# A change to a kernel

A Trainium2 kernel in raw Bass. Each change is traced through the code before it is run; then its result is given, and at the end why.

## The inputs

The reference program's inputs, by name, type and shape:

~~~text
L0_attn_x: float32 [8, 256, 128]
L0_attn_w_qkv: float32 [384, 128]
L0_attn_w_out: float32 [128, 128]
L0_ffn_w_gate_w: float32 [128, 8]
L0_ffn_w_gate_b: float32 [8]
L0_ffn_W1: float32 [8, 128, 32]
L0_ffn_b1: float32 [8, 32]
L0_ffn_W2: float32 [8, 32, 128]
L0_ffn_b2: float32 [8, 128]
L1_attn_w_kv_down: float32 [128, 128]
L1_attn_w_kv_up: float32 [128, 2048]
L1_attn_w_q: float32 [128, 1024]
L1_attn_w_out: float32 [1024, 128]
L1_ffn_w_in: float32 [512, 128]
L1_ffn_w_out: float32 [128, 256]
L1_ffn_w1: float32 [512, 128]
L1_ffn_w2: float32 [8, 128, 256]
L1_ffn_wg: float32 [2, 128]
L1_ffn_we: float32 [8, 128]
L1_ffn_gb: float32 [2]
L1_ffn_eb: float32 [8]
~~~

## The kernel

This version passes the check below. Parts that the changes do not touch are left out, as marked.

~~~python
from contextlib import ExitStack
import concourse.bass as bass
from concourse import mybir
F32 = mybir.dt.float32
F32R = mybir.dt.float32r
BF16 = mybir.dt.bfloat16
ALU = mybir.AluOpType
ACT = mybir.ActivationFunctionType
AX_X = mybir.AxisListType.X
B, S, D = 8, 256, 128
C = S // 128
NT = B * C
# ... lines 13 to 15 left out
K_TOP = S // 2
NH, HD = 16, 64
NP = NH // 2
# ... lines 19 to 23 left out
CHUNK = sum(CUTS.values()) // NT
PARTS = (slice(0, 2), slice(2, 6), slice(6, NT))
NK = B * NP
UW = D + 1
# ... lines 28 to 34 stand in the diff
GATE_LINKS = sum(GATE_PARTS)
def build(nc, x_in, wqkv0, wout0, wgate0, bgate0, w1_0, b1_0, w2_0, b2_0, wcut, wgate1, bgate1, wdt_in, wraw_in,
          c_ident, c_identb, c_causal, c_maskneg, c_expand, c_rows, c_desc, out):
    with ExitStack() as ctx:
# ... lines 39 to 42 left out
        X = sb("X", [128, NT, D])
# ... lines 44 to 49 left out
        w2a = sb("w2a", [128, 2, D])
# ... lines 51 to 53 left out
        at, parts = 0, {}
        for name, cols in CUTS.items():
            parts[name] = (whi[:, at:at + cols], wlo[:, at:at + cols])
            at += cols
# ... lines 58 to 60 left out
        fold = sb("fold", [128, 1 + NP])
        A_hi, A_lo, N_hi, N_lo = (sb(n, [128, NH * D], F32R) for n in ("A_hi", "A_lo", "N_hi", "N_lo"))
        kvT = sb("kvT", [128, 2, NP, D])
# ... lines 64 to 66 left out
        ident = sb("ident", [128, 128])
# ... lines 68 to 75 left out
        mv = sb("mv", [128, NT, 2])
        veps = sb("veps", [128, NT])
        rstd = sb("rstd", [128, NT])
        neghalf = sb("neghalf", [128, NT])
        rstd3 = rstd[:, :, None]
        shift = sb("shift", [128, NT])
        xn = sb("xn", [128, C, D])
        xn2 = sb("xn2", [128, C, D])
        xT = sb("xT", [128, S])
        oT = sb("oT", [128, S])
# ... lines 86 to 101 left out
        rank = [sb(f"rank{i}", [B * E, S]) for i in range(2)]
        top8 = sb("top8", [B * E, 8])
        selb = sb("selb", [B * E, S], BF16)
        self32 = sb("self32", [128, S])
        hs = early[:, 0:B * 2 * S].rearrange("p (b n t) -> p b n t", b=B, n=2)
        hm = mid[:, 0:4 * S].rearrange("p (r n t) -> p r n t", r=2, n=2)
        b2b = mid[:, 4 * S:4 * S + B * D].rearrange("p (b d) -> p b d", b=B)
        x2_hi, x2_lo = sb("x2_hi", [128, B, S], F32R), sb("x2_lo", [128, B, S], F32R)
# ... lines 110 to 115 stand in the diff
        wk_raw, wv_raw = wraw[:, 0, :], wraw[:, 1, :]
        wq_raw, wo_raw = (wraw[:, n, :].rearrange("p (k a) -> p k a", k=NP) for n in (2, 3))
        warm = sb("warm", [1, 1])
        pT = sb("pT", [128, 2, 3 * S])
# ... lines 120 to 126 left out
        sums = mid[:, :].rearrange("p (c a) -> p c a", c=C)
        acc4 = sums[:, :, 0:512].rearrange("p c (e d) -> p c e d", e=4)
        acc2 = sums[:, :, 512:768].rearrange("p c (e d) -> p c e d", e=2)
        acc1 = sums[:, :, 768:896]
        PS = ctx.enter_context(nc.psum_tensor("PS", [128, 8, 512], F32))
        PSf = PS[:, :, :].rearrange("p k c -> p (k c)")
        Y = PS[:, 5:7, 0:C * UW].rearrange("p h (c d) -> p h c d", c=C)
        block = ctx.enter_context(nc.Block())
        names = """ld_x0 ld_x1 ld_x2 ld_w0 ld_wa ld_w1 ld_w2 ld_st0 ld_st1 ones w_split w_hi out_done
# ... lines 136 to 142 stand in the diff
            s5g_vec s5g_d s5g_e
            f_ha f_hb f_th f_th2 f_g f_ghi f_glo f_sh f_ex f_pr f_ad f_s1 f_y f_r1""".split()
        s = {n: sem(n) for n in names}
        apart_regs = []
# ... lines 147 to 185 left out
        def chunks(eng, stages):
            for p in range(NT + 10):
                for lag, stage in stages:
                    k = p - lag
                    if 0 <= k < NT:
                        stage(k, k % C, k // C)
# ... lines 192 to 197 left out
        def a_steps(eng, stages, first=-2, last=NK + 12):
            for i in range(first, last):
                for stage in stages:
                    stage(i)
# ... lines 202 to 220 left out
        def _(sp):
            for n, T in enumerate(PARTS):
                sp.dma_start(X[:, T, :], x_in[:, T, :]).then_inc(s[f"ld_x{n}"], 16)
# ... lines 224 to 241 left out
            with sp.Fori(0, B) as b:
                sp.wait_ge(s["f_y"], b + 1)
                sp.dma_start(out[:, b, :, :], X[:, :, :].rearrange("p (b c) d -> p b c d", c=C)[:, b, :, :]).then_inc(s["out_done"], 16)
            sp.wait_ge(s["out_done"], 16 * B)
        Xb = X[:, :, :].rearrange("p (b c) d -> p b c d", c=C)
# ... lines 247 to 255 left out
        def _(pool):
# ... lines 257 to 263 left out
            def root(stage, n, T=slice(0, C)):
                pool.wait_ge(s[stage + "_va"], n)
                pool.tensor_tensor(rstd[:, T], veps[:, T], neghalf[:, T], ALU.pow).then_inc(s[stage + "_rs"], 1)
            def key_values(k, c, b):
# ... lines 268 to 274 left out
                pool.tensor_tensor(slot.rearrange("p (e h d) -> p e h d", e=LD + 1, h=LH),
                                   v9[:, c, :, :][:, :, :, None].broadcast_to([128, LD + 1, LH, LD]),
                                   qk[:, c, D:2 * D].rearrange("p (h d) -> p h d", h=LH)[:, None, :, :].broadcast_to([128, LD + 1, LH, LD]),
                                   ALU.mult).then_inc(s["s1_kv"], 1)
            def cut_low(k, c, b):
                pool.wait_ge(s["w_hi"], k + 1)
                pool.tensor_tensor(wloc[:, k, :], wstage[:, c, :], whic[:, k, :].bitcast(F32), ALU.subtract).then_inc(s["w_split"], 1)
            def fold_out(k, c, b):
                if k == 6:
# ... lines 284 to 287 left out
                    pool.tensor_tensor(wdt[:], wdt[:], fold[:, 0:1].broadcast_to([128, D]), ALU.subtract).then_inc(s["m_fold"], 1)
                if k in (8, 10, 12, 14):
                    p = slice(k - 8, k - 6)
                    pool.wait_ge(s["m_fc"], 1)
                    pool.tensor_tensor(wq_raw[:, p], wq_raw[:, p], fold[:, 1 + p.start:1 + p.stop, None].broadcast_to([128, 2, D]),
                                       ALU.subtract).then_inc(s["m_fold"], 1)
            def shift0(part):
                T = PARTS[part]
                pool.tensor_scalar(shift[:, T], mv[:, T, 0], -1.0, None, ALU.mult).then_inc(s["s1_ms"], 1)
                pool.wait_ge(s["s1_ms"], part)
                pool.wait_ge(s["s1_rs"], part + 1)
                pool.tensor_tensor(shift[:, T], shift[:, T], rstd[:, T], ALU.mult).then_inc(s["s1_sn"], 1)
            def last_root(k, c, b):
# ... lines 301 to 306 left out
            def root1(k, c, b):
                if k == NT - 1:
                    pool.wait_ge(s["s1_va15"], 1)
                    pool.tensor_tensor(rstd[:, k:], veps[:, k:], neghalf[:, k:], ALU.pow).then_inc(s["s1_rs15"], 1)
                if k == NT - 1 or c == 0 and k < NT - 2:
                    return
                T = slice(k - c, k + 1)
                pool.wait_ge(s["s1_mv"], k + 1)
                pool.tensor_scalar(veps[:, T], mv[:, T, 1], LN_EPS, None, ALU.add).then_inc(s["s1_rs2"], 1)
                pool.tensor_scalar(shift[:, T], mv[:, T, 0], -1.0, None, ALU.mult).then_inc(s["s1_rs2"], 1)
                pool.wait_ge(s["s1_rs2"], 3 * b + 2)
# ... lines 318 to 324 stand in the diff
                hi, lo = made_tiles(i)
                pool.tensor_tensor(lo, made32[:, i % 2], hi.bitcast(F32), ALU.subtract).then_inc(s["m_lo"], 1)
            pool.wait_ge(s["ld_w1"], 16 * 12)
            pool.wait_ge(s["s2_rt"], C)
            for i in range(2):
                made_low(i)
            pool.memset(b2b, 0.0).then_inc(s["s3_b2"], 1)
            pool.wait_ge(s["s3_b2"], 1)
            pool.tensor_tensor(b2b[0:B * E], b2a[:, None, :].broadcast_to([B * E, B, D]), rows[:, :, None].broadcast_to([B * E, B, D]),
                               ALU.mult).then_inc(s["s3_b2"], 1)
# ... lines 335 to 338 left out
            root("s3", 1, slice(C, 2 * C))
            def causal_zeros(i):
# ... lines 341 to 343 left out
                for blk in (pT[:, i % 2, 0:2 * S].rearrange("k (h q) -> k h q", h=2)[:, :, 0:128],
                            pT[:, i % 2, 2 * S:3 * S].rearrange("k (h q) -> k h q", h=2)):
# ... lines 346 to 348 left out
            def choose(i):
                work, b = next_slot(i)
                if work == "spread" and b >= 2:
                    pool.wait_ge(s["s3_ms"], b - 1)
                    pool.wait_ge(s["s3_g"], b + 1)
                    pool.tensor_tensor(hm[:, b % 2], hm[:, b % 2], hs[:, b], ALU.mult).then_inc(s["s3_hm"], 1)
            def root3(i):
                if i % NP == 0 and 0 < i <= NK:
# ... lines 357 to 363 stand in the diff
                    pool.wait_ge(s["f_pr"], 2 * n + 2)
                    pool.tensor_tensor(acc4[:, c], prod[:, c, 0:4, :], prod[:, c, 4:8, :], ALU.add).then_inc(s["f_ad"], 1)
                    pool.wait_ge(s["f_ad"], 2 * n + 1)
                    pool.tensor_tensor(acc2[:, c], acc4[:, c, 0:2, :], acc4[:, c, 2:4, :], ALU.add).then_inc(s["f_ad"], 1)
# ... lines 368 to 370 left out
                    pool.tensor_tensor(acc1[:, c], acc2[:, c, 0, :], acc2[:, c, 1, :], ALU.add).then_inc(s["f_s1"], 1)
# ... lines 372 to 374 left out
        def _(act):
            def turned_output(k, c, b):
# ... lines 377 to 379 left out
                act.copy(oT[:, 128 * c:128 * c + 128], PS[:, 6, 128:256]).then_inc(s["s1_oTs"], 1)
            def turned_tokens(k, c, b):
                act.wait_ge(s["s1_xT"], k + 1)
                if from_(k, 2):
                    act.wait_ge(s["s1_qkv"], k - 1)
                act.copy(xT[:, 128 * c:128 * c + 128], PS[:, 6, 0:128]).then_inc(s["s1_xTs"], 1)
            def exponentials(k, c, b):
                act.wait_ge(s["s1_qkv"], k + 1)
                act.activation(neg[:], PS[:, 7, 0:2 * D], ACT.Relu, scale=-1.0).then_inc(s["s1_rel"], 1)
                if from_(k, 2):
                    act.wait_ge(s["s1_kv"], k - 1)
                act.copy(v9[:, c, 0:LD, :], PS[:, 7, 2 * D:3 * D].rearrange("p (h e) -> p e h", h=LH)).then_inc(s["s1_vs"], 1)
# ... lines 392 to 394 left out
                act.activation(ex[:, c, :], neg[:], ACT.Exp, scale=-1.0).then_inc(s["s1_exp"], 1)
            def cut_high(k, c, b):
                act.wait_ge(s[f"ld_st{c}"], 16 * (b + 1))
                act.copy(whic[:, k, :], wstage[:, c, :]).then_inc(s["w_hi"], 1)
            act.wait_ge(s["ones"], 1)
            act.activation(warm[:], ones[0:1, 0:1], ACT.Exp)
            def keys_values(i):
                act.wait_ge(s["m_kv"], i + 1)
                act.activation(kvT[:, i // 2, 4 * (i % 2):4 * (i % 2) + 4, :], PS[:, KEYS_BANKS[i], :].rearrange("p (k a) -> p k a", k=4),
                               ACT.Copy, scale=1.0 if i // 2 else float(HD) ** -0.5).then_inc(s["m_kvs"], 1)
            def first_keys(k, c, b):
                if k == NT - 1:
                    keys_values(0)
                    keys_values(1)
            def apply1a(k, c, b):
# ... lines 410 to 414 left out
                act.wait_ge(s["s1_xT"], k - 1)
                act.activation(xn[:, c, :], X[:, k, :], ACT.Identity, bias=shift[:, k:k + 1], scale=rstd[:, k:k + 1]).then_inc(s["s1_xna"], 1)
            def apply1b(k, c, b):
                if k == NT - 1 or c == 0 and k < NT - 2:
# ... lines 419 to 436 stand in the diff
                    last = act.activation(hs[:, b, half, :], PS[:, b % 2, S * half:S * half + S], ACT.Gelu, bias=b1a[:, half:half + 1])
                last.then_inc(s["s3_g"], 1)
            def made_high(i):
                act.wait_ge(s["m_p"], i + 1)
# ... lines 441 to 443 left out
                act.copy(made32[:, i % 2], ps).then_inc(s["m_32"], 1)
                act.copy(made_tiles(i)[0], ps).then_inc(s["m_hi"], 1)
# ... lines 446 to 448 left out
            keys_values(2)
            keys_values(3)
# ... lines 451 to 454 left out
            for i in range(2, 8):
                gelu(i)
                made_high(i)
            act.activation(warm[:], ones[0:1, 0:1], ACT.Exp)
# ... lines 459 to 464 stand in the diff
                k = i + 2
                if not 0 <= k < NK:
                    return
                act.wait_ge(s["a_q"], k + 1)
                if k >= RING:
                    act.wait_ge(s["a_st"], k - RING + 1)
                act.copy(q_hi[:, k % RING], PS[:, 0, :].rearrange("p (h t) -> p h t", h=2)).then_inc(s["a_qh"], 1)
            def exps(i):
# ... lines 473 to 477 left out
                act.activation(pT[:, i % 2, :], PSf[:, 3 * 512:3 * 512 + 3 * S], ACT.Exp).then_inc(s["a_exp"], 1)
            def maxima(i):
# ... lines 480 to 484 left out
                for c in range(C):
                    for h in range(2):
                        row = 32 * (2 * c + h)
                        last = act.copy(q_hi[0:1, k % RING, h, 128 * c:128 * c + 128], PS[row:row + 1, 1, 0:128])
                last.then_inc(s["a_mc"], 1)
            def keep_values(i):
# ... lines 491 to 496 left out
                act.copy(u129[:, g // 2 % RING, g % 2, :, 0:D], PS[:, 7, :].rearrange("p (h d) -> p h d", h=4)).then_inc(s["a_us"], 1)
            def turned3(b):
# ... lines 499 to 501 left out
                act.copy(xT[:], PS[:, 7, 0:S]).then_inc(s["a3_xs"], 1)
                act.copy(x3_hi[:, b, :], PS[:, 7, 0:S]).then_inc(s["a3_hi"], 1)
            def logits3(b):
# ... lines 505 to 507 left out
                act.copy(gcb[:, b, :, 0:2], lg[:, :, 0:2]).then_inc(s["a3_lgs"], 1)
            def slot(i):
                work, b = next_slot(i)
                if work == "spread" and b >= 2:
                    act.wait_ge(s["s3_m"], b + 1)
                    act.wait_ge(s["s3_o"], b - 1)
                    act.copy(hm[:, b % 2], PS[:, 7, :].rearrange("p (n t) -> p n t", n=2)).then_inc(s["s3_ms"], 1)
# ... lines 515 to 523 left out
            def tanh(b, par):
# ... lines 525 to 527 left out
                act.activation(th, PS[:, 0:2, :].rearrange("p n (m t) -> p (n m) t", m=2), ACT.Tanh, scale=0.5).then_inc(s["f_th"], 1)
            def hidden_high(b, par):
# ... lines 530 to 532 left out
                act.copy(hT_hi[:, par], hg).then_inc(s["f_ghi"], 1)
# ... lines 534 to 559 left out
        def _(v):
            def statistics(k):
                return v.bn_stats(stats[:, k, :], X[:, k, :])
            def moments1(part):
# ... lines 564 to 573 left out
                v.tensor_scalar(veps[:, T], mv[:, T, 1], LN_EPS, None, ALU.add).then_inc(s["s1_va"], 1)
            def moments(b, link, start, stage, at=0):
# ... lines 576 to 581 left out
                v.tensor_scalar(veps[:, at:at + C], mv[:, at:at + C, 1], LN_EPS, None, ALU.add).then_inc(s[stage + "_va"], 1)
# ... lines 583 to 589 left out
            def apply1(k, c, b):
                if k == 0:
                    v.wait_ge(s["s1_rs"], 1)
                if k < 2:
                    v.tensor_scalar(xn[:, c, :], X[:, k, :], mv[:, k, 0:1], rstd3[:, k, :],
                                    ALU.subtract, ALU.mult).then_inc(s["s1_xn"], 1)
                if k in (1, 3):
                    moments1(1 + k // 2)
            def features(k, c, b):
                if from_(k, 2):
                    v.wait_ge(s["s1_kv"], k - 1)
                    v.wait_ge(s["s1_mul"], k - 1)
                v.wait_ge(s["s1_exp"], k + 1)
                v.scalar_tensor_tensor(out=qk[:, c, :], in0=PS[:, 7, 0:2 * D], scalar=0.0,
                                       in1=ex[:, c, :], op0=ALU.max, op1=ALU.add).then_inc(s["s1_phi"], 1)
            def times_queries(k, c, b):
                v.wait_ge(s["s1_pre"], k + 1)
                v.tensor_tensor(mul.rearrange("p (g e a) -> p g e a", g=3, e=3),
                                PS[:, 3 * c:3 * c + 3, 0:3 * D].rearrange("p g (e a) -> p g e a", e=3),
                                qk[:, c, 0:D][:, None, None, :].broadcast_to([128, 3, 3, D]), ALU.mult).then_inc(s["s1_mul"], 1)
            def sums(k, c, b):
                v.wait_ge(s["s1_mul"], k + 1)
                v.tensor_reduce(den0[:], mul[:, D * LD:].rearrange("p (n d) -> p n d", d=LD), AX_X, ALU.add).then_inc(s["s1_den"], 1)
                v.tensor_reduce(PS[:, 3 * c, 3 * D:4 * D], mul[:, 0:D * LD].rearrange("p (n d) -> p n d", d=LD), AX_X,
                                ALU.add).then_inc(s["s1_num"], 1)
            def guard(k, c, b):
                v.wait_ge(s["s1_den"], 3 * k + 1)
                v.tensor_scalar(den0[:], den0[:], EPS, None, ALU.max).then_inc(s["s1_den"], 1)
            def attention(k, c, b):
# ... lines 619 to 624 left out
                v.tensor_tensor(o0[:, c, :].rearrange("p (h e) -> p e h", h=LH),
                                PS[:, 3 * c, 3 * D:4 * D].rearrange("p (e h) -> p e h", e=LD),
                                den0[:][:, None, :].broadcast_to([128, LD, LH]), ALU.mult).then_inc(s["s1_o"], 1)
            def residual1(k, c, b):
# ... lines 629 to 637 stand in the diff
                if k == NT - 1:
# ... lines 639 to 648 stand in the diff
            wideE = [128, NT, E]
            def over(t):
                return t[:].broadcast_to(wideE)
            descb = desc[:, None, :].broadcast_to(wideE)
            link(v.tensor_tensor(gate[:], LG, bg0[:, None, :].broadcast_to(wideE), ALU.add))
            link(v.tensor_reduce(gm[:], gate[:], AX_X, ALU.max))
            v.tensor_tensor(ga[:], gate[:], over(gm), ALU.subtract).then_inc(s["s2_d"], 1)
            v.wait_ge(s["s2_d"], 1)
            link(v.scalar_tensor_tensor(out=gc[:], in0=ga[:], scalar=0.0, in1=descb, op0=ALU.is_equal, op1=ALU.mult))
            link(v.tensor_reduce(gs[:], gc[:], AX_X, ALU.max))
            link(v.tensor_tensor(gc[:], gc[:], over(gs), ALU.is_equal))
            link(v.scalar_tensor_tensor(out=gd[:], in0=gc[:], scalar=-1e30, in1=ga[:], op0=ALU.mult, op1=ALU.add))
            link(v.tensor_reduce(gm[:], gd[:], AX_X, ALU.max))
            link(v.tensor_tensor(gd[:], gd[:], over(gm), ALU.is_equal))
            link(v.tensor_tensor(gd[:], gd[:], descb, ALU.mult))
# ... lines 664 to 666 left out
            v.tensor_reduce(gs[:], gb_[:], AX_X, ALU.add)
            link(v.tensor_tensor(gc[:], gc[:], gd[:], ALU.add))
            v.reciprocal(gs[:], gs[:])
            link(v.tensor_tensor(gate[:], gb_[:], gc[:], ALU.mult))
            link(v.tensor_tensor(gate[:], gate[:], over(gs), ALU.mult))
            link(v.tensor_reduce(dsum[:], gate[:].rearrange("p (b c) e -> p (c e) b", c=C), AX_X, ALU.add))
            link(v.tensor_scalar(dsum[:], dsum[:], EPS, None, ALU.add))
            link(v.reciprocal(dsum[:], dsum[:]))
            for c in range(C):
                v.scalar_tensor_tensor(out=route[:, c], in0=gate[:].rearrange("p (b c) e -> p c b e", c=C)[:, c], scalar=float(B),
                                       in1=dsum[:, None, E * c:E * c + E].broadcast_to([128, B, E]),
                                       op0=ALU.mult, op1=ALU.mult).then_inc(s["s2_rt"], 1)
            v.wait_ge(s["s2_rT"], 1)
            link(v.tensor_copy(rank[0][:], PS[0:B * E, 2, 0:S]))
# ... lines 681 to 684 left out
            v.tensor_scalar(self32[0:B * E], rank[(K_TOP // 8) % 2][:], 0.0, None, ALU.is_lt).then_inc(s["s2_sel"], 1)
            def choose(b, bank):
                v.wait_ge(s["s3_g"], b + 1)
                v.wait_ge(s["s3_m"], b + 1)
# ... lines 689 to 694 stand in the diff
                link, count = chain(v, "s3_vec")
                moments(b, link, b * 2, "s3", C)
            def apply_s3(b):
                if b >= 1:
                    v.wait_ge(s["s3_xT"], b)
                normalised(b, "s3", b + 1, xn2, 1, C).then_inc(s["s3_xn"], 1)
            def low_tokens(b, bank):
                v.wait_ge(s["s3_hi"], b + 1)
                v.tensor_tensor(x2_lo[:, b, :], PS[:, bank, 0:S], x2_hi[:, b, :].bitcast(F32), ALU.subtract).then_inc(s["s3_lo"], 1)
            choose(0, 3)
# ... lines 705 to 708 left out
            def low_queries(i):
# ... lines 710 to 713 left out
                v.tensor_tensor(q_lo[:, k % RING], PS[:, 0, :].rearrange("p (h t) -> p h t", h=2), q_hi[:, k % RING].bitcast(F32),
                                ALU.subtract).then_inc(s["a_ql"], 1)
            def row_max(i):
# ... lines 717 to 723 left out
                v.tensor_reduce(negm[:, k % 2, 0, :, 0], PS[:, 2, 0:S].rearrange("p (h t) -> p h t", h=2), AX_X, ALU.max,
# ... lines 725 to 743 left out
            def moments3(b):
                link, count = chain(v, "a3_vec")
                v.wait_ge(s["a_yn"], NP * (b + 1))
# ... lines 747 to 751 left out
            def low3(b):
                v.wait_ge(s["a3_hi"], b + 1)
                v.tensor_tensor(x3_lo[:, b, :], PS[:, 7, 0:S], x3_hi[:, b, :].bitcast(F32), ALU.subtract).then_inc(s["a3_lo"], 1)
# ... lines 755 to 775 left out
            def hidden(b, par):
                v.wait_ge(s["f_th"], b + 1)
                v.scalar_tensor_tensor(out=th, in0=th, scalar=1.0, in1=a_ps, op0=ALU.add, op1=ALU.mult).then_inc(s["f_th2"], 1)
            def hidden_gated(b, par):
# ... lines 780 to 783 left out
                v.scalar_tensor_tensor(out=hg, in0=th, scalar=0.5, in1=b_ps, op0=ALU.mult, op1=ALU.mult).then_inc(s["f_g"], 1)
            def hidden_low(b, par):
                v.wait_ge(s["f_ghi"], b + 1)
                v.tensor_tensor(hT_lo[:, par], hg, hT_hi[:, par].bitcast(F32), ALU.subtract).then_inc(s["f_glo"], 1)
            def gate_part(n, part):
# ... lines 789 to 802 left out
                if part == 0:
# ... lines 804 to 807 left out
                    v.tensor_tensor(less[:, :, 0:2], groups[:, :, 0:2], over(top, 2), ALU.subtract).then_inc(s["s5g_d"], 1)
# ... lines 809 to 852 left out
            def weigh(b, c, n):
# ... lines 854 to 857 left out
                v.tensor_tensor(prod[:, c, 4 * n:4 * n + 4, :], PS[:, EXPERT_BANKS[2 * c + n], :].rearrange("p (m d) -> p m d", m=4),
                                gateb[:, b, c, 4 * n:4 * n + 4][:, :, None].broadcast_to([128, 4, D]), ALU.mult).then_inc(s["f_pr"], 1)
            def final(b):
                v.wait_ge(s["f_s1"], C * b + C)
                v.wait_ge(s["f_sh"], b + 1)
                v.tensor_tensor(Xb[:, b, :, :], Xb[:, b, :, :], PS[:, 6, 0:S].rearrange("p (c d) -> p c d", c=C), ALU.add).then_inc(s["f_r1"], 1)
                v.wait_ge(s["f_r1"], b + 1)
                v.tensor_tensor(Xb[:, b, :, :], Xb[:, b, :, :], acc1, ALU.add).then_inc(s["f_y"], 1)
# ... lines 866 to 888 left out
        def _(pe):
            def transposes(bank, src, sem_name):
# ... lines 891 to 893 left out
            def turn_output(k, c, b):
                pe.wait_ge(s["s1_o"], k + 1)
                if k >= 1:
                    pe.wait_ge(s["s1_res"], k)
# ... lines 898 to 901 left out
                pe.transpose(PS[:, 6, 128:256], o0[:, c, :], ident[:]).then_inc(s["s1_oT"], 1)
            def turn_tokens(k, c, b):
# ... lines 904 to 906 left out
                if k >= 5:
                    pe.wait_ge(s["s1_oTs"], k - 4)
                    pe.wait_ge(s["s1_res"], k - 4)
                pe.transpose(PS[:, 6, 0:128], xn[:, c, :], ident[:]).then_inc(s["s1_xT"], 1)
            def project1(k, c, b):
# ... lines 912 to 915 left out
            def project_output(k, c, b):
# ... lines 917 to 920 left out
            def sums_of(k, c, b, g):
                w, dst = slice(3 * D * g, 3 * D * g + 3 * D), PS[:, 3 * c + g, 0:3 * D]
                if c == 0:
                    return pe.matmul(dst, causal[:], kv[:, b % 2, w], start=True, stop=True)
                return pe.matmul(dst, causal[:], kv[:, 2, w], start=False, stop=True, skip_group_check=True)
            def states(k, c, b):
# ... lines 927 to 929 left out
                if k >= 2:
                    pe.wait_ge(s["s1_mul"], k - 1)
                if c == 0 and k >= 8:
                    pe.wait_ge(s["s1_x1s"], k // 2 - 3)
                sums_of(k, c, b, 1)
                sums_of(k, c, b, 2)
            def states0(k, c, b):
                if k >= 2:
                    pe.wait_ge(s["s1_o"], k - 1)
                sums_of(k, c, b, 0).then_inc(s["s1_pre"], 1)
            def carry(k, c, b):
                if c == 1:
                    pe.wait_ge(s["s1_kv"], k)
                    if k >= 2:
                        pe.wait_ge(s["s1_mul"], k - 1)
                    for g in (1, 2, 0):
                        if g == 0 and k >= 2:
                            pe.wait_ge(s["s1_o"], k - 1)
                        pe.matmul(PS[:, 3 * c + g, 0:3 * D], ones[:], kv[:, b % 2, 3 * D * g:3 * D * g + 3 * D],
                                  start=True, stop=False, skip_group_check=True)
# ... lines 950 to 973 stand in the diff
                    pe.wait_ge(s["s1_x1s"], b + 1)
# ... lines 975 to 983 stand in the diff
                w = (wk_raw, wv_raw)[i // 2]
                for t in range(4):
                    o = 128 * (4 * (i % 2) + t)
                    last = pe.matmul(PS[:, KEYS_BANKS[i], 128 * t:128 * t + 128], w[:, o:o + 128], wdt[:], start=True, stop=True)
                last.then_inc(s["m_kv"], 1)
            def first_keys(k, c, b):
                if k == NT - 1:
                    pe.wait_ge(s["ld_w2"], 16 * 5)
                    pe.wait_ge(s["m_fold"], 5)
                    pe.wait_ge(s["s1_phi"], NT)
# ... lines 994 to 1006 stand in the diff
                for half in range(2):
                    last = pe.matmul(PS[:, b % 2, S * half:S * half + S], w1a[:, half, :], x1T[:, b, :], start=True, stop=True)
                last.then_inc(s["s3_h"], 1)
            def multiplied(i):
                pe.wait_ge(s["m_kvs"], 2 if i < 2 else 4)
                if i >= 2:
                    pe.wait_ge(s["m_hi"], i - 1)
                of_n, p0, e = made_part(i)
                h = slice(HD * e, HD * e + HD)
                for t in range(4):
                    w, m = (kvT[h, 1, p0 + t, :], wo_raw[h, p0 + t, :]) if of_n else (wq_raw[h, p0 + t, :], kvT[h, 0, p0 + t, :])
                    last = pe.matmul(PS[:, 7 - e, 128 * t:128 * t + 128], w, m, start=True, stop=True)
                last.then_inc(s["m_p"], 1)
            pe.wait_ge(s["ld_w1"], 16 * 12)
# ... lines 1021 to 1028 stand in the diff
            keep_awake(2, 8)
            for c in range(C):
                pe.wait_ge(s["s2_rt"], c + 1)
                last = pe.transpose(PS[0:B * E, 2, 128 * c:128 * c + 128], route[:, c, :, :].rearrange("p b e -> p (b e)"), ident[:])
# ... lines 1033 to 1036 left out
            keep_awake(5, 12)
            pe.wait_ge(s["w_split"], NT)
            pe.wait_ge(s["s3_b2"], 2)
            pe.wait_ge(s["s2_sel"], 1)
            def spread(b, bank):
# ... lines 1042 to 1061 stand in the diff
            def project(i):
                k = i + 2
                if not 0 <= k < NK:
                    return
                b, p = k // NP, k % NP
                if k >= 1:
                    pe.wait_ge(s["a_ql"], k)
                if p == 0:
                    pe.wait_ge(s["s3_hi"], b + 1)
                    pe.wait_ge(s["s3_lo"], b + 1)
                for h in range(2):
                    w = slice(D * (2 * p + h), D * (2 * p + h) + D)
                    last = mm3(pe, PS[:, 0, S * h:S * h + S], (A_hi[:, w], A_lo[:, w]), (x2_hi[:, b, :], x2_lo[:, b, :]))
                last.then_inc(s["a_q"], 1)
            def scores(i):
# ... lines 1077 to 1079 left out
                b, r = k // NP, k % RING
# ... lines 1081 to 1083 left out
                for bank, c in ((1, 1), (2, 0)):
                    keys = 128 * (c + 1)
                    for h in range(2):
                        pe.matmul(PS[:, bank, keys * h:keys * h + keys], q_hi[:, r, h, 128 * c:128 * c + 128], x2_hi[:, b, 0:keys],
                                  start=(h == 0), stop=False, skip_group_check=True)
                    last = pe.matmul(PS[:, bank, 0:2 * keys].rearrange("p (h t) -> p h t", h=2)[:, :, 128 * c:128 * c + 128], identb[:],
                                     maskneg[:, None, :].broadcast_to([128, 2, 128]), start=False, stop=True, skip_group_check=True)
                last.then_inc(s["a_s"], 1)
            def turn_max(i):
# ... lines 1093 to 1097 left out
                pe.transpose(PS[0:97, 1, 0:128], four, ident[:]).then_inc(s["a_mT"], 1)
# ... lines 1099 to 1111 left out
            def attend(i):
# ... lines 1113 to 1117 left out
                pe.wait_ge(s["a_us"], NP * b + 2 * (p // 2) + 2)
# ... lines 1119 to 1127 left out
            def values(i):
# ... lines 1129 to 1135 left out
                if work == "spread" and n >= 2:
                    pe.wait_ge(s["s3_ms"], n - 1)
# ... lines 1138 to 1167 left out
            def hidden(b, ns):
# ... lines 1169 to 1171 left out
                for n in ns:
                    for m in range(2):
                        o = 512 * (n % 2) + 256 * (n // 2) + 128 * m
                        last = mm3(pe, PS[:, n, S * m:S * m + S], (wh_hi[:, o:o + 128], wh_lo[:, o:o + 128]), x3)
                    if n == 1:
                        last.then_inc(s["f_ha"], 1)
                    if n == 3:
                        last.then_inc(s["f_hb"], 1)
            def beginning(i):
                if i == NK - 1:
# ... lines 1182 to 1187 stand in the diff
            project(-1)
            turn_max(-1)
            slot(-1)
            values(-1)
            a_steps(pe, (project, beginning, scores_t, slot, scores, attend, turn_max, values), first=0, last=NK)
# ... lines 1193 to 1198 left out
            def outputs(b, par):
                pe.wait_ge(s["f_glo"], b + 1)
                for c in range(C):
                    t = slice(128 * c, 128 * c + 128)
                    for n in range(2):
# ... lines 1204 to 1209 left out
                        for m in range(2):
                            w = slice(1024 * m + 512 * n, 1024 * m + 512 * n + 512)
# ... lines 1212 to 1216 left out
                for c in range(C):
                    t = slice(128 * c, 128 * c + 128)
# ... lines 1219 to 1280 left out
~~~

## The check

Each version is built for the chip and then run in the instruction-level simulator with its race detector on. The run must end, and the outputs must be finite and agree with the reference within bounds. A version can fail by a data race, a semaphore race, a deadlock, NaN or inf, wrong values, a read of memory that it has not written, or a refusal by the build. The simulator fills memory that was never written with NaN and refuses most reads of bytes that still belong to an earlier tile.

## Change 1, to the kernel above

~~~diff
--- before.py
+++ after.py
@@ -28,7 +28,8 @@
 RING = 4
 EXPERT_BANKS = (4, 5, 7, 4)
 KEYS_BANKS = (7, 5, 3, 5)
-AWAKE = 9
+LATE = 5
+AWAKE = 10
 GATE = (slice(0, C * (B - 2)), slice(C * (B - 2), NT))
 GATE_STEP = NP * (B - 2) + 4
 GATE_PARTS = (4, 6, 2, 5, 6, 7)
@@ -110,6 +111,9 @@
         q_hi, q_lo = (sb(n, [128, RING, 2, S], F32R) for n in ("q_hi", "q_lo"))
         x1T = sb("x1T", [128, B, S])
         x1n = kvT[:, 1, 0:C, :]
+        bx = x1T
+        def x1n_of(b):
+            return xn if b == B - 1 else x1n
         U = sb("U", [128, RING * C * 4 * UW])
         u129 = U[:, :].rearrange("p (r c h d) -> p r c h d", r=RING, c=C, h=4)
         wraw = U[:, 0:4 * NH * HD].rearrange("p (n a) -> p n a", n=4)
@@ -136,7 +140,7 @@
             s1_va s1_rs s3_va s3_rs s3_res nh s1_ms s1_sn s1_xn s1_xna s1_xn1 s1_x15 s1_va15 s1_rs15 s1_xT s1_xTs s1_qkv s1_rel s1_exp s1_vs s1_phi s1_kv s1_pre s1_mul
             s1_den s1_num s1_o s1_oT s1_oTs s1_pr s1_res s1_stat s1_mv s1_rs2 s1_sh s1_x1T s1_x1s s1_lg s1_vec
             s2_vec s2_d s2_e s2_rt s2_rT s2_sel
-            s3_b2 s3_h s3_g s3_m s3_ms s3_hm s3_o s3_xn s3_xT s3_hi s3_lo s3_vec
+            s3_b2 s3_c s3_cs s3_cx s3_h s3_g s3_m s3_ms s3_hm s3_o s3_xn s3_xT s3_hi s3_lo s3_vec
             m_fc m_fold m_kv m_kvs m_p m_32 m_hi m_lo
             a_q a_qh a_ql a_s a_max a_mT a_mc a_st a_exp a_msk a_y a_rec a_half a_yn a_u a_us
             a3_va a3_rs a3_vec a3_xn a3_xT a3_hi a3_xs a3_lo a3_lg a3_lgs
@@ -318,7 +322,7 @@
                 pool.tensor_tensor(rstd[:, T], veps[:, T], neghalf[:, T], ALU.pow).then_inc(s["s1_rs2"], 1)
                 pool.wait_ge(s["s1_rs2"], 3 * b + 3)
                 pool.tensor_tensor(shift[:, T], shift[:, T], rstd[:, T], ALU.mult).then_inc(s["s1_sh"], 1)
-            chunks(pool, ((7, root1), (2, key_values), (2, cut_low), (2, last_root), (2, fold_out)))
+            chunks(pool, ((2, key_values), (7, root1), (2, cut_low), (2, last_root), (2, fold_out)))
             def made_low(i):
                 pool.wait_ge(s["m_32"], i + 1)
                 pool.wait_ge(s["m_hi"], i + 1)
@@ -357,7 +361,15 @@
                     root("a3", i // NP)
                 if i % NP == 2 and i // NP < B - 1:
                     root("s3", i // NP + 2, slice(C, 2 * C))
-            a_steps(pool, (causal_zeros, choose, root3))
+            def add_constants(i):
+                b, r = i // NP, i % NP
+                if r == 5 and b + 2 < B:
+                    constant(b + 2)
+            def constant(b):
+                pool.wait_ge(s["s3_cs"], b // 2 + 1 if b < B - 1 else 4)
+                pool.tensor_tensor(Xb[:, b], Xb[:, b], bx[:, b, :].rearrange("p (c d) -> p c d", c=C), ALU.add).then_inc(s["s3_cx"], 1)
+            constant(1)
+            a_steps(pool, (causal_zeros, choose, root3, add_constants), first=0)
             def add_experts(b):
                 for c in range(C):
                     n = C * b + c
@@ -419,18 +431,24 @@
                     return
                 act.wait_ge(s["s1_sh"], b + 1)
                 if b >= 1:
-                    act.wait_ge(s["s1_x1T"], b)
+                    act.wait_ge(s["s1_x1T"], min(b, B - 2))
+                if b == B - 1:
+                    act.wait_ge(s["s1_xT"], NT)
                 for j in range(c + 1):
                     n = C * b + j
-                    last = act.activation(x1n[:, j, :], X[:, n, :], ACT.Identity, bias=shift[:, n:n + 1], scale=rstd[:, n:n + 1])
+                    last = act.activation(x1n_of(b)[:, j, :], X[:, n, :], ACT.Identity, bias=shift[:, n:n + 1], scale=rstd[:, n:n + 1])
                 last.then_inc(s["s1_xn1"], 1)
-            def turned1(k, c, b):
-                if c == 0:
-                    return
+            def turned_sequence(b):
                 act.wait_ge(s["s1_x1T"], b + 1)
                 act.copy(x1T[:, b, :].rearrange("p (c t) -> p c t", c=C), PS[:, 1:3, 3 * D:4 * D]).then_inc(s["s1_x1s"], 1)
+            def turned1(k, c, b):
+                if c == 1 and b < LATE:
+                    turned_sequence(b)
+            def turned1_late(k, c, b):
+                if c == 1 and b >= LATE:
+                    turned_sequence(b)
             chunks(act, ((1, turned_tokens), (5, turned_output), (9, turned1), (0, apply1a), (1, exponentials), (8, apply1b), (2, cut_high),
-                         (7, first_keys)))
+                         (8, turned1_late), (4, first_keys)))
             def gelu(b):
                 act.wait_ge(s["s3_h"], b + 1)
                 for half in range(2):
@@ -459,6 +477,11 @@
             def high_tokens(b, bank):
                 act.wait_ge(s["s3_xT"], b + 1)
                 act.copy(x2_hi[:, b, :], PS[:, bank, 0:S]).then_inc(s["s3_hi"], 1)
+            for n in range(3):
+                act.wait_ge(s["s3_c"], n + 1)
+                act.copy(bx[:, 2 * n + 1:2 * n + 3, :], PS[:, n, :].rearrange("p (b t) -> p b t", b=2)).then_inc(s["s3_cs"], 1)
+            act.wait_ge(s["s3_c"], 4)
+            act.copy(bx[:, B - 1, :], PS[:, 6, 0:S]).then_inc(s["s3_cs"], 1)
             high_tokens(0, 4)
             act.wait_ge(s["ones"], 2)
             def high_queries(i):
@@ -629,9 +652,18 @@
                 v.wait_ge(s["s1_pr"], k + 1)
                 v.tensor_tensor(X[:, k, :], X[:, k, :], PS[:, 6, 2 * D:3 * D], ALU.add).then_inc(s["s1_res"], 1)
             def statistics1(k, c, b):
-                v.wait_ge(s["s1_res"], k + 1)
-                statistics(k).then_inc(s["s1_stat"], 1)
+                if k < NT - 3:
+                    v.wait_ge(s["s1_res"], k + 1)
+                    statistics(k).then_inc(s["s1_stat"], 1)
+            def last_statistics(k, c, b):
+                if k >= NT - 3:
+                    v.wait_ge(s["s1_res"], k + 1)
+                    statistics(k).then_inc(s["s1_stat"], 1)
+                    moments_of(k)
             def aggregate1(k, c, b):
+                if k < NT - 3:
+                    moments_of(k)
+            def moments_of(k):
                 v.wait_ge(s["s1_stat"], k + 1)
                 v.bn_aggr(mv[:, k, :], stats[:, k, :]).then_inc(s["s1_mv"], 1)
             def last_tokens(k, c, b):
@@ -639,10 +671,10 @@
                     v.wait_ge(s["s1_mv"], NT)
                     v.tensor_scalar(veps[:, k:], mv[:, k:, 1], LN_EPS, None, ALU.add).then_inc(s["s1_va15"], 1)
                     v.wait_ge(s["s1_rs15"], 1)
-                    v.wait_ge(s["s1_x1T"], B - 1)
-                    v.tensor_scalar(x1n[:, c, :], X[:, k, :], mv[:, k, 0:1], rstd3[:, k, :], ALU.subtract, ALU.mult).then_inc(s["s1_x15"], 1)
-            chunks(v, ((4, times_queries), (4, sums), (6, statistics1), (0, apply1), (4, guard), (6, aggregate1), (2, features), (4, attention),
-                       (5, residual1), (6, last_tokens)))
+                    v.wait_ge(s["s1_xT"], NT)
+                    v.tensor_scalar(xn[:, c, :], X[:, k, :], mv[:, k, 0:1], rstd3[:, k, :], ALU.subtract, ALU.mult).then_inc(s["s1_x15"], 1)
+            chunks(v, ((4, times_queries), (4, sums), (2, features), (6, statistics1), (0, apply1), (4, guard), (6, aggregate1), (4, attention),
+                       (5, residual1), (5, last_statistics), (5, last_tokens)))
             link, _ = chain(v, "s2_vec")
             v.wait_ge(s["s1_lg"], B)
             v.wait_ge(s["ld_w1"], 16 * 12)
@@ -689,6 +721,8 @@
                 v.tensor_tensor(hm[:, b % 2], PS[:, bank, :].rearrange("p (n t) -> p n t", n=2), hs[:, b], ALU.mult).then_inc(s["s3_hm"], 1)
             def residual_s3(b, bank):
                 v.wait_ge(s["s3_o"], b + 1)
+                if b >= 1:
+                    v.wait_ge(s["s3_cx"], b)
                 v.tensor_tensor(Xb[:, b, :, :], Xb[:, b, :, :], PS[:, bank, 0:S].rearrange("p (c d) -> p c d", c=C), ALU.add).then_inc(s["s3_res"], 1)
             def moments_s3(b):
                 v.wait_ge(s["s3_res"], b + 1)
@@ -950,24 +984,12 @@
             def keep_awake(bank, count):
                 for _ in range(count):
                     pe.matmul(PS[:, bank, 0:128], ones[:], ones[:], start=True, stop=True)
+            def awake(k, c, b):
+                if k < 2:
+                    keep_awake(5, 5)
             pe.wait_ge(s["ones"], 1)
             keep_awake(5, AWAKE)
             pe.wait_ge(s["ld_w0"], 16 * 2)
-            def turn1(k, c, b):
-                if c == 0:
-                    return
-                if b == B - 1:
-                    logits1((b - 1,))
-                    keep_awake(0, 6)
-                pe.wait_ge(s["s1_xn1"], b + 1)
-                pe.wait_ge(s["s1_mul"], min(2 * b + 7, NT))
-                if b >= 1:
-                    pe.wait_ge(s["s1_x1s"], b)
-                for j in range(C):
-                    if C * b + j == NT - 1:
-                        pe.wait_ge(s["s1_x15"], 1)
-                    last = pe.transpose(PS[:, 1 + j, 3 * D:4 * D], x1n[:, j, :], ident[:])
-                last.then_inc(s["s1_x1T"], 1)
             def logits1(bs):
                 pe.wait_ge(s["s1_mul"], NT)
                 for b in bs:
@@ -975,9 +997,25 @@
                     for j in range(C):
                         last = pe.matmul(LG[:, C * b + j, :], x1T[:, b, 128 * j:128 * j + 128], wg0[:], start=True, stop=True)
                     last.then_inc(s["s1_lg"], 1)
-            def last_logits(k, c, b):
-                if k == NT - 1:
-                    logits1(range(4))
+            def turn_sequence(b):
+                pe.wait_ge(s["s1_xn1"], b + 1)
+                pe.wait_ge(s["s1_mul"], min(2 * b + 7, NT - 1))
+                if b >= 1:
+                    pe.wait_ge(s["s1_x1s"], b)
+                for j in range(C):
+                    if C * b + j == NT - 1:
+                        pe.wait_ge(s["s1_x15"], 1)
+                    last = pe.transpose(PS[:, 1 + j, 3 * D:4 * D], x1n_of(b)[:, j, :], ident[:])
+                last.then_inc(s["s1_x1T"], 1)
+            def turn1(k, c, b):
+                if c == 1 and b < LATE:
+                    turn_sequence(b)
+            def turn1_late(k, c, b):
+                if c == 0 or b < LATE:
+                    return
+                turn_sequence(b)
+                if b == B - 2:
+                    logits1((b - 1, b))
             def keys_values(i):
                 if i == 3:
                     pe.wait_ge(s["m_kvs"], 2)
@@ -994,13 +1032,13 @@
                     keys_values(0)
                     pe.wait_ge(s["s1_mul"], NT)
                     keys_values(1)
+                    logits1(range(2))
             def project_last(k, c, b):
                 if k == NT - 1:
-                    logits1(range(4, B - 2))
-                    pe.wait_ge(s["s1_o"], NT)
-                    keys_values(2)
-            chunks(pe, ((5, turn_output), (1, turn_tokens), (3, states), (5, project_output), (3, states0), (9, turn1), (1, project1), (2, carry),
-                        (4, first_keys), (4, last_logits), (5, project_last)))
+                    logits1(range(2, LATE))
+                    keep_awake(0, 2)
+            chunks(pe, ((5, turn_output), (1, turn_tokens), (3, states), (5, project_output), (3, states0), (1, project1), (9, turn1), (2, carry),
+                        (1, awake), (4, first_keys), (8, turn1_late), (5, project_last)))
             def hidden0(b):
                 if b >= 2:
                     pe.wait_ge(s["s3_g"], b - 1)
@@ -1021,8 +1059,10 @@
             pe.wait_ge(s["s1_oTs"], NT)
             pe.wait_ge(s["s1_res"], NT)
             logits1((B - 1,))
+            pe.wait_ge(s["s1_o"], NT)
+            keys_values(2)
+            keys_values(3)
             multiplied(0)
-            keys_values(3)
             multiplied(1)
             hidden0(0)
             hidden0(1)
@@ -1042,20 +1082,35 @@
                 for half in range(2):
                     last = pe.matmul(PS[:, bank, S * half:S * half + S], expand[:, b, 128 * half:128 * half + 128], selb[:], start=True, stop=True)
                 last.then_inc(s["s3_m"], 1)
+            def constants(b, bank, at):
+                for c in range(C):
+                    t = slice(128 * c, 128 * c + 128)
+                    last = pe.matmul(PS[:, bank, at + 128 * c:at + 128 * c + 128], self32[:, t], b2b[:, b, :], start=(c == 0 and at == 0),
+                                     stop=False, skip_group_check=True)
+                return last
             def outputs0(b, bank):
                 pe.wait_ge(s["s3_hm"], b + 1)
                 for c in range(C):
                     t = slice(128 * c, 128 * c + 128)
                     for half in range(2):
-                        pe.matmul(PS[:, bank, t], hm[:, b % 2, half, t], w2a[:, half, :], start=(half == 0), stop=False)
-                    last = pe.matmul(PS[:, bank, t], self32[:, t], b2b[:, b, :], start=False, stop=True)
+                        last = pe.matmul(PS[:, bank, t], hm[:, b % 2, half, t], w2a[:, half, :], start=(half == 0 and b > 0), stop=(half == 1),
+                                         skip_group_check=(b == 0))
                 last.then_inc(s["s3_o"], 1)
             def turn_s3(b, bank):
                 pe.wait_ge(s["s3_xn"], b + 1)
                 transposes(bank, xn2, "s3_xT")
             spread(0, 3)
+            constants(0, 5, 0)
+            pe.wait_ge(s["s3_g"], B)
+            constants(1, 0, 0)
+            constants(2, 0, S).then_inc(s["s3_c"], 1)
             outputs0(0, 5)
-            keep_awake(3, 10)
+            for b in range(3, B - 1):
+                last = constants(b, (b - 1) // 2, S * ((b - 1) % 2))
+                if b % 2 == 0:
+                    last.then_inc(s["s3_c"], 1)
+            pe.wait_ge(s["m_hi"], 8)
+            constants(B - 1, 6, 0).then_inc(s["s3_c"], 1)
             turn_s3(0, 4)
             pe.wait_ge(s["s3_lo"], 1)
             pe.wait_ge(s["m_lo"], 8)
@@ -1182,6 +1237,7 @@
                     for name in ("a_ql", "a_mc", "a_max"):
                         pe.wait_ge(s[name], NK)
                     hidden(0, (0, 1))
+            pe.wait_ge(s["s3_cs"], 4)
             project(-2)
             values(-2)
             scores(-1)
~~~

### Trace

1. Inventory of the hunks, in diff order.
- Constants: LATE = 5, AWAKE 10.
- `bx = x1T`; `x1n_of(7)` is `xn`.
- New semaphores s3_c, s3_cs, s3_cx.
- Pool: `key_values` before `root1`; new `constant` adds bx into Xb; `a_steps` starts at 0.
- Act: `apply1b` waits and destination for b=7; `turned1` split at LATE; `first_keys` lag 7→4; four copies from banks 0, 1, 2, 6 into bx.
- Vector: statistics of k=13..15 move to lag 5; `last_tokens` writes xn at lag 5; `features` moves earlier; `residual_s3` waits s3_cx.
- PE: `awake` on bank 5; turns and logits regrouped; `keys_values(2)` later and `(3)` before `multiplied(0)`; bias matmuls leave `outputs0` for `constants` on banks 5, 0, 1, 2, 6; wait s3_cs ≥ 4 before `project(-2)`.

2. `x1n_of`. For b=7, act writes xn[:,0] at k=14 and vector writes xn[:,1] at k=15. Could these overwrite tokens that PE still reads? Both writers wait s1_xT ≥ 16, so all 16 token transposes are complete. PE turns b=7 after s1_xn1 ≥ 8 and s1_x15 ≥ 1. The act wait of min(b, 6) leaves b=7 at 6, which is enough because b=7 no longer touches x1n. For b=6 it is s1_x1T ≥ 6, so turn 5 has read x1n.

3. Banks 1 and 2, columns 384:512. The wait is now `min(2 * b + 7, NT - 1)`. Vector reads banks 0..2 only for even k, and the last is k=14, which s1_mul = 15 marks; k=15 uses banks 3..5. For b=0 PE stands at p=10 with states issued up to k=7, and s1_mul ≥ 7 covers k=6. A middle trip, b=3 (p=16), has states up to 13 and s1_mul ≥ 13 covers k=12. Act's read is guarded by `s1_x1s >= b` before the next turn and by `k // 2 - 3` in `states`: k=14 waits 4. No collision.

4. Deadlock near the end of `chunks`.
- p=19: PE `first_keys` needs phi 16 and mul 16. Vector produces mul 16 at p=19 from pre 16, issued by PE at p=18. Act first does `apply1b(11)`, then `turned1_late(5)`, then `first_keys`.
- That act order needs checking: `turned1_late(5)` waits s1_x1T ≥ 6, which PE gives after `first_keys`. PE `first_keys` issues keys_values(0) and (1) with no m_kvs wait (only i==3 has it), then `logits1(range(2))`, then turn 5 with xn1 ≥ 6. Act then finds m_kv 2. No cycle.
- p=20: PE `turn_output(15)` waits s1_o 16, then act `turned_output(15)`, PE projection, vector `residual1(15)`, statistics, and s1_va15. Vector waits s1_rs15, which pool reaches at p=22 after needing only mv ≥ 15. mv 15 was given at vector p=19.
- p=21: `logits1((5, 6))` needs the act copy of b=6, at act p=21 after `apply1b(13)`.
- p=22..23: act writes b=7, PE turns it and act copies it. The order closes.

5. Counts. Logits run for 0-1, 2-4, 5-6 and 7, giving s1_lg = 8. `statistics1(12)` at p=18 stands before `last_statistics(13)` at p=18, so s1_stat and s1_mv rise in order; k=14 follows at 19 and k=15 at 20.

6. Pool and vector reordering. `key_values(k)` at p=k+2 depends on features at vector p=k+2, whose predecessors `times_queries(k-2)` and sums need PE p=k+1. `root1` of k-5 needs mv from vector p=k+1. Neither needs the other. The qk overwrite still waits s1_mul ≥ k-1.

7. `awake` writes bank 5 at p=1 and 2. The first real user is `carry(1)` at p=3 with start=True. `keep_awake(0, 2)` at p=20 follows the s1_o ≥ 16 wait in `turn_output(15)`, so vector is finished with bank 0's numerators. The LG location is left out; the earlier code also wrote those columns of bank 0 between logits.

8. `keys_values(2)` now follows `logits1((7,))`. Bank 3 is free by s1_o ≥ 16. Its result goes into kvT[:,1,0:4], over x1n; act writes it after m_kv ≥ 3, which follows turn 6 in PE's order of completion. `keys_values(3)` waits m_kvs ≥ 2, so bank 5 has been read. `multiplied(0)` needs only m_kvs 2, so act's order around it cannot deadlock.

9. `constants(0, 5, 0)`. c=0 has start=True and clears bank 5's bits; c=1 has start=False onto clear bits and overwrites. `outputs0(0, 5)` has start=False throughout and adds; nothing starts bank 5 in between. The Trainium skill's PSUM page gives this rule: a start clears the bits of the whole bank and leaves the data. Inputs: s2_sel ≥ 1 and s3_b2 ≥ 2 are waited earlier.

10. Other constants. b=1 starts bank 0, b=2 uses columns 256:512 with clear bits; likewise 3/4 in bank 1 and 5/6 in bank 2; b=7 in bank 6. Do readers linger? Banks 0 and 1: s3_g ≥ 8 ends every Gelu read. Bank 2: s2_sel follows the rank copy. Bank 6: m_hi ≥ 8 ends act's reads. These groups never carry stop=True, but they have skip_group_check, and stop has no effect on the hardware data. Whether the builder objects cannot be settled from the printed lines.

11. bx over x1T. Act's first copy waits s3_c ≥ 1, issued by PE after s3_g ≥ 8, hence after all `hidden0` reads and all logits. Increments come at b=2, 4, 6, 7, giving 1..4, and act copies bx[1:3], [3:5], [5:7], [7]. Shapes are [128,2,256] each, then [128,256].

12. Pool adds. Waits for b=1..7 are 1,2,2,3,3,4,4 and the needed values are 1,1,2,2,3,3,4; each is enough. `constant(1)` runs before `a_steps`, and b=2..7 at i=5,13,..,45, giving s3_cx = 7. `residual_s3(b)` waits s3_cx ≥ b. `constant` waits only on s3_cs, so vector cannot be deadlocked by it: root s3 for sequence b+2 comes at i=8b+10, after the add at 8b+5. Older reads of Xb by act and vector are ordered through xn1, PE, s3_c and s3_cs. Operands are all SBUF, legal for Pool. Sequence 0 receives its bias in PSUM and the others through pool, once each.

13. `first=0` drops pool steps -2 and -1. `root3` is idle there (remainders 6 and 7). `choose` acts only for b ≥ 2. `causal_zeros` has left-out lines; its pT work belongs to exponentials of steps from 0 on, as far as is printed.

14. PE before attention: `s3_cs >= 4` precedes `project(-2)` on bank 0 and scores on 1 and 2, so act's copies are complete. `turn_s3` uses bank 4. Act's `high_tokens(0, 4)` now follows the copies, and PE gives s3_c 4 before `turn_s3`; no cycle.

15. Weighing. No fault was found. The riskiest new access is act's write of bx over x1T, closed by `pe.wait_ge(s["s3_g"], B)` ahead of the first s3_c increment. Remaining doubt lies in left-out lines: the LG bank, `causal_zeros` and slot timing. The forecast is that the version passes.

Verdict before the run: it passes the check (chance of passing: 83 in 100).

### Result

The version passed the check.

## Why change 1 passed

A near version failed with a data race:

~~~text
PsumBankConflict: PSUM bank conflict (core 0): PE WRITE(PS) and the earlier Activation READ(PS) both use PSUM bank 0, partitions 0-31, and nothing orders them: the earlier instruction is Activation instruction #165 and engine PE is only synchronized with Activation instructions through #163.
Prior Instruction I-1065 : ACT Activation out=[dt.float32@early_set+3328:[[4160, 128], [1, 256]]] in=[dt.float32@PS_set+256:[[4096, 128], [1, 256]], dt.float32@b1a_set+1:[[2, 128], [1, 1]], 1, 0] func=ActivationFunctionType.Gelu  update:S[s3_g]++1
[cut]
~~~

From that version to this one:

~~~diff
--- before.py
+++ after.py
@@ -1102,4 +1102,5 @@
             spread(0, 3)
             constants(0, 5, 0)
+            pe.wait_ge(s["s3_g"], B)
             constants(1, 0, 0)
             constants(2, 0, S).then_inc(s["s3_c"], 1)
~~~

The tightest place is the reuse of bank 0 by `constants(1, 0, 0)`. Act's Gelu reads `PS[:, b % 2, ...]`, so sequences 0, 2, 4 and 6 are read from bank 0 and the odd ones from bank 1. The last `hidden0`, b = 7, waits only `s3_g` ≥ 6, which covers Gelu 0 to 5. Sequence 6 may still be read from bank 0, and sequence 7 from bank 1.

`pe.wait_ge(s["s3_g"], B)` asks for all eight, so both banks are free before PE writes the bias products.

The near version lacks exactly that line. Its message names a PE write and Act's Gelu read in bank 0. The output offset 3328 is 6 × 512 + 256, that is `hs` for b = 6, half 1, with input at `PS_set+256`. PE was synchronized through Act instruction #163 and the read was #165. The PE write is likely the one of `constants(1, 0, 0)`; the message does not name it.

The kernel before the change had no bias product in bank 0. Its next printed write there, `project(-2)`, waits `s3_hi`, which Act gives after the Gelus on its in-order queue.

The deciding rule is the Trainium skill's PSUM rule: two engines on one bank and quadrant need a semaphore between them. The message applies the same rule.

On a chip. No chip run of this version is shown, and a pass in the simulator leaves that open.

The trace in hindsight. The forecast was right. Step 10 decided it: "s3_g ≥ 8 ends every Gelu read" is the condition the near version lacked. Step 15 misplaces the risk: the x1T overwrite does not depend on `pe.wait_ge(s["s3_g"], B)`, although that wait also implies it. PE's x1T reads come before the matmul that raises `s3_c`, and the Trainium skill says matmuls complete in program order, so `s3_c` ≥ 1 already closes that overwrite; the quoted line closes banks 0 and 1. The builder doubt in step 10, about groups with no `stop=True`, is settled by the pass. Steps 7 and 13 rested partly on left-out lines (the place of `LG`, `causal_zeros`); the pass found no fault there.

To carry over. When new matmuls reuse PSUM banks that another engine drains in alternation, count the last wait on that drain: a producer two buffers deep leaves the last two reads uncovered, and the reuse needs a wait that covers the last read of each reused bank, for example for the count that marks it or for a later compute instruction of that engine.
